# A change to a kernel

A Trainium2 kernel in raw Bass. Each change is traced through the code before it is run; then its result is given, and at the end why.

## The inputs

The reference program's inputs, by name, type and shape:

~~~text
x: float32 [16, 128, 256]
ctx_1024: float32 [16, 128, 128]
fside_BxSx2_0: float32 [16, 128, 2]
L0_xattn_Wq: float32 [256, 256]
L0_xattn_Wkv: float32 [128, 512]
L0_xattn_Wout: float32 [256, 256]
L0_xattn_bout: float32 [256]
L0_ffn_gate_w: float32 [32, 256]
L0_ffn_w_gate_up: float32 [32, 256, 352]
L0_ffn_w_down: float32 [32, 176, 256]
L0_ffn_ws_gate_up: float32 [256, 704]
L0_ffn_ws_down: float32 [352, 256]
~~~

## The kernel

This version passes the check below. Parts that the changes do not touch are left out, as marked.

~~~python
from contextlib import ExitStack
import numpy as np
import concourse.bass as bass
from concourse import mybir
ALU = mybir.AluOpType
ACT = mybir.ActivationFunctionType
AX = mybir.AxisListType
F32 = mybir.dt.float32
F16 = mybir.dt.float16
U32 = mybir.dt.uint32
P = 128
NB, D, DC = 16, 256, 128
NH, HD = 32, 8
QUADS, SLOT = NH // 4, 32
DK = D // P
MAXROW = 3 * HD
HALF = SLOT // 2
SCALE = float(1.0 / np.sqrt(np.float32(HD)))
EPS = 1e-5
TWO_PI = 6.283185
BIG = 12582912.0
NE, INNER, TOPK, CAP = 32, 176, 6, 48
GROUPS, TOPG = 8, 3
SHARED = 2 * INNER
ROUTE_SCALE = 16.0
WUP = 64.0
RESIDENT = 10
IH = INNER // 2
T = NB * P
NPAIR, LANE = NE // 2, 64
GANG = 4
USED = LANE + CAP
FIND = 8
HUGE, USED_UP = 3.0e38, -3.0e38
class Batch:
    def __init__(self, half, par):
        self.half, self.par = half + par // 2, par % 2
# ... lines 38 to 40 left out
def at_least(eng, sem, count):
    if not isinstance(count, int) or count > 0:
        eng.wait_ge(sem, count)
def build(nc, x, ctx_in, pos, wq, wkv, wout, bout, gate_w, w_gu, w_dn, ws_gu, ws_dn, out):
    with ExitStack() as es:
        def keep(name, shape, dt=F32):
            return es.enter_context(nc.sbuf_tensor(name, shape, dt))
        def sem(name):
            return es.enter_context(nc.semaphore(name))
        X = keep("X", [P, NB, D])
        identf = keep("identf", [P, P])
# ... lines 52 to 64 left out
        self.sem = sem
# ... lines 66 to 74 left out
    def load_first(self, eng, pair, part):
        if part < 2:
            eng.dma_start(self.first_gu[:, pair, part], self.pairs_gu[:, pair, part]).then_inc(self.first_in, 16)
        else:
            eng.dma_start(self.first_dn[:, pair], self.pairs_dn[:, pair]).then_inc(self.first_in, 16)
    def load(self, eng, pair):
        place = pair % len(self.gu)
        for e in range(2):
            eng.dma_start(self.gu[place][:, e], self.w_gu[:, 2 * pair + e]).then_inc(self.pair_in[place], 16)
        eng.dma_start(self.dn[place], self.w_dn[:, 2 * pair:2 * pair + 2]).then_inc(self.pair_in[place], 16)
# ... lines 85 to 89 left out
class Ahead:
# ... lines 91 to 98 left out
    def load(self, eng, part, raw):
        gate_w, ws_gu, ws_dn = self.sources
        if part < DK:
            eng.dma_start(raw[:, part, :], ws_gu[part * P:part * P + P]).then_inc(self.wsg_in, 16)
        if part == DK:
            eng.dma_start(self.WSD[:, 0:2, :], ws_dn[0:2 * P].rearrange("(c p) n -> p c n", p=P)).then_inc(self.w2_in, 16)
        if part == DK + 1:
            eng.dma_start(self.WSD[0:SHARED - 2 * P, 2, :], ws_dn[2 * P:SHARED]).then_inc(self.w2_in, 16)
            eng.dma_start(self.gw[:, :], gate_w).then_inc(self.gw_in, 16)
    def split_hi(self, act, raw):
        act.wait_ge(self.wsg_in, 16 * DK)
        act.activation(self.WSG[:, :, 0, :], raw[:, :, :], ACT.Copy, scale=WUP).then_inc(self.wsg_hi, 1)
    def split_lo(self, dve, raw):
        dve.wait_ge(self.wsg_hi, 1)
        dve.scalar_tensor_tensor(out=self.WSG[:, :, 1, :], in0=raw[:, :, :], scalar=WUP, in1=self.WSG[:, :, 0, :],
                                 op0=ALU.mult, op1=ALU.subtract).then_inc(self.wsg_lo, 1)
    PARTS = DK + 2
def attention(nc, sem, X, identf, st2, ring, ahead, x, ctx_in, pos, wq, wkv, wout, bout):
    with ExitStack() as es:
        def sb(name, shape, dt=F32):
            return es.enter_context(nc.sbuf_tensor(name, shape, dt))
        POS = sb("POS", [P, NB, 2])
        WQ = sb("WQ", [P, DK, D])
        WKV = sb("WKV", [P, 2 * D])
        WO = sb("WO", [P, DK, D])
        BO = sb("BO", [P, D])
        identh = sb("identh", [P, P], F16)
        CT = [sb(f"CT{i}", [P, DC]) for i in range(2)]
        xn = sb("xn", [P, D])
        xcT = [sb(f"xcT{i}", [P, 3, P]) for i in range(2)]
        t1 = sb("t1", [P, 2 * D])
        t2 = sb("t2", [P, 2 * D])
        rot = sb("rot", [P, 2 * D])
        tokst = [sb(f"tokst{i}", [P, 2, NH, SLOT], F16) for i in range(2)]
        qst = [sb(f"qst{i}", [P, QUADS, P], F16) for i in range(2)]
        kT = sb("kT", [P, QUADS, P], F16)
        kz = [sb(f"kz{i}", [P, 4, QUADS, P], F16) for i in range(2)]
        V = [sb(f"V{i}", [P, NH * SLOT + SLOT]) for i in range(2)]
# ... lines 137 to 140 left out
        OT = sb("OT", [P, 4, P])
        rec = sb("rec", [P, NH // 2, 2])
        attn = sb("attn", [P, D])
        attnT = sb("attnT", [P, DK, P])
        st1 = sb("st1", [P, NB, 6])
        mv1 = sb("mv1", [P, NB, 2])
        rs1 = sb("rs1", [P, NB, 1])
        nb1 = sb("nb1", [P, NB, 1])
        ang = sb("ang", [P, 2, NB, 2, 2])
        turns = sb("turns", [P, 2, NB, 2, 2])
        raw_wsg = sb("raw_wsg", [P, DK, 2 * SHARED])
        RC = sb("RC", [P, NB, 4, 2])
        RS = sb("RS", [P, NB, 4, 2])
        bank = [es.enter_context(nc.psum_tensor(f"bank{i}", [P, 512], F32)) for i in range(8)]
        SB, STB, OB, M0, M1 = bank[0:2], bank[2:4], bank[4:6], bank[6], bank[7]
        x_in = [sem(f"x_in{i}") for i in range(4)]
        pos_in, w_in, bo_in = sem("pos_in"), sem("w_in"), sem("bo_in")
        ctx_in_s = [sem(f"ctx_in{i}") for i in range(2)]
        consts, consts2, kz_zero = sem("consts"), sem("consts2"), sem("kz_zero")
        mx_zero = sem("mx_zero")
        stat1, mv1_ok, std1, rs1_ok = sem("stat1"), sem("mv1_ok"), sem("std1"), sem("rs1_ok")
        turn_s, sin_s, rope_tab = sem("turn_s"), sem("sin_s"), sem("rope_tab")
        xn_ok, x_biased = sem("xn_ok"), sem("x_biased")
        xcT_mm, xcT_ok = sem("xcT_mm"), sem("xcT_ok")
        qk_mm, rope_ok, tokst_ok = sem("qk_mm"), sem("rope_ok"), sem("tokst_ok")
        rot_ok, hi_ok = ([sem(f"{n}_{w}") for w in "qk"] for n in ("rot_ok", "hi_ok"))
        qstT_mm, kstT_mm, qst_ok, kT_ok = sem("qstT_mm"), sem("kstT_mm"), sem("qst_ok"), sem("kT_ok")
        kz_in = [sem(f"kz_in{i}") for i in range(2)]
# ... lines 169 to 172 left out
        ob_mm, rec_ok, attn_ok = sem("ob_mm"), sem("rec_ok"), sem("attn_ok")
        attnT_mm, attnT_ok, wo_mm, x1_ok, st2_ok = (sem(n) for n in ("attnT_mm", "attnT_ok", "wo_mm", "x1_ok", "st2_ok"))
        xr = x.rearrange("b p d -> p b d")
        def periods(eng, period):
            for n in range(-3, 2):
                period(Batch(n // 2, n % 2))
            with eng.Fori(0, 5) as i:
                for u in range(2):
                    period(Batch(i, 2 + u))
            for n in range(12, NB + 2):
                period(Batch(n // 2, n % 2))
        def inside(b, lo=0, hi=NB - 1):
            return not isinstance(b.n, int) or lo <= b.n <= hi
        def split(eng, m):
            at_least(eng, rope_ok, m.n + 1)
            at_least(eng, tokst_ok, 2 * m.n)
            for w in (1, 0):
                part = slice(w * D, w * D + D)
                eng.tensor_tensor(rot[:, part], t1[:, part], t2[:, part], ALU.add).then_inc(rot_ok[w], 1)
            for w in (1, 0):
                eng.wait_ge(consts2, 6)
                at_least(eng, rot_ok[w], m.n + 1)
                hi = tokst[m.par][:, w, :, 0:HD]
                r = rot[:, w * D:w * D + D].rearrange("p (h d) -> p h d", d=HD)
                eng.tensor_copy(hi, r).then_inc(hi_ok[w], 1)
                eng.wait_ge(consts2, 6)
                at_least(eng, hi_ok[w], m.n + 1)
                a = (2 - w) * HD
                eng.tensor_tensor(tokst[m.par][:, w, :, a:a + HD], r, hi, ALU.subtract)
                a = (1 + w) * HD
                eng.tensor_copy(tokst[m.par][:, w, :, a:a + HD], hi).then_inc(tokst_ok, 1)
        block = es.enter_context(nc.Block())
        @block.sync
        def _(sp):
            sp.dma_start(POS[:, :, :], pos.rearrange("b p a -> p b a")).then_inc(pos_in, 16)
            for c in range(4):
                sp.dma_start(X[:, 4 * c:4 * c + 4, :], xr[:, 4 * c:4 * c + 4, :]).then_inc(x_in[c], 16)
                if c == 0:
                    sp.dma_start(CT[0][:, :], ctx_in[0]).then_inc(ctx_in_s[0], 16)
                    sp.dma_start(WQ[:, :, :], wq.rearrange("(c p) n -> p c n", p=P)).then_inc(w_in, 16)
                    sp.dma_start(WKV[:, :], wkv).then_inc(w_in, 16)
                    sp.dma_start(WO[:, :, :], wout.rearrange("(c p) n -> p c n", p=P)).then_inc(w_in, 16)
                    sp.dma_start(BO[:, :], bout.rearrange("(a n) -> a n", a=1).broadcast_to([P, D])).then_inc(bo_in, 16)
            def period(b):
                m1, m4 = b + 1, b + 4
                if inside(m1):
                    if isinstance(b.n, int) and b.n < 1:
                        sp.wait_ge(kz_zero, 2)
                        sp.wait_ge(kT_ok, m1.n + 1)
                    else:
                        sp.wait_ge(exp_ok, QUADS * b.n)
                    for j in range(4):
                        sp.dma_start(kz[m1.par][32 * j:32 * j + 32, j, :, :],
                                     kT[32 * j:32 * j + 32, :, :]).then_inc(kz_in[m1.par], 16)
                for g in (1, 3, 5, 7):
                    who, half = (b, (g + 3) // 2) if g < 5 else (m1, (g - 5) // 2)
                    if inside(who):
                        k = 4 * who.n + half
                        sp.wait_ge(mxs_ok, k + 1)
                        sp.dma_start(qst[who.par][MAXROW:P:SLOT, 2 * half:2 * half + 2, :],
                                     mxs[half % 2][:, :]).then_inc(mr_in[half % 2], 16)
                    if g == 1 and inside(m4):
                        at_least(sp, xcT_mm, m4.n - 1)
                        sp.wait_ge(consts, 2)
                        sp.dma_start(CT[m4.par][:, :], ctx_in[m4.n]).then_inc(ctx_in_s[m4.par], 16)
            periods(sp, period)
        @block.gpsimd
        def _(pool):
            pool.memset(identf[:, :], 0.0).then_inc(consts, 1)
            pool.memset(identh[:, :], 0.0).then_inc(consts, 1)
            pool.wait_ge(consts, 2)
            for m in (identf, identh):
                pool.affine_select(out=m[:, :], in_=m[:, :], compare_op=ALU.not_equal, fill=1.0, base=0,
                                   pattern=[[-1, P]], channel_multiplier=1).then_inc(consts2, 1)
            for i in range(2):
                pool.memset(tokst[i][:, :, :, MAXROW:SLOT], 0.0).then_inc(consts2, 1)
            pool.wait_ge(consts2, 4)
            for i in range(2):
                pool.memset(tokst[i][:, 1, :, MAXROW:MAXROW + 1], 1.0).then_inc(consts2, 1)
            for i in range(2):
                pool.memset(V[i][:, :], 0.0).then_inc(consts, 1)
            pool.wait_ge(consts, 4)
            for i in range(2):
                pool.memset(Vh[i][:, :, :, HD], 1.0).then_inc(consts, 1)
            pool.memset(ahead.zero[:, :], 0.0).then_inc(ahead.zero_ok, 1)
            def add_bias(m):
                at_least(pool, xn_ok, m.n + 1)
                pool.tensor_tensor(X[:, m.n, :], X[:, m.n, :], BO[:, :], ALU.add).then_inc(x_biased, 1)
            pool.wait_ge(bo_in, 16)
            def period(b):
                if inside(b + 3):
                    add_bias(b + 3)
                    if isinstance(b.n, int) and b.n == -3:
                        for i in range(2):
                            pool.memset(kz[i][:, :, :, :].rearrange("p j q t -> p (j q t)").bitcast(F32), 0.0).then_inc(kz_zero, 1)
                    if not (isinstance(b.n, int) and b.n == -3):
                        split(pool, b + 3)
            periods(pool, period)
        @block.scalar
        def _(act):
            act.wait_ge(turn_s, 5)
            act.activation(ang[:, :, :, :, :], turns[:, :, :, :, :], ACT.Sin, scale=TWO_PI).then_inc(sin_s, 1)
            def std(a, e, k):
                act.wait_ge(mv1_ok, 2 * k + 2)
                act.activation(rs1[:, a:e, 0], nb1[:, a:e, 0], ACT.Sqrt).then_inc(std1, 1)
            std(0, 4, 0)
            def norm(m):
                act.wait_ge(rs1_ok, 2 if isinstance(m.n, int) and m.n < 4 else 4)
                at_least(act, xcT_mm, m.n)
                act.activation(xn[:, :], X[:, m.n, :], ACT.Identity, bias=nb1[:, m.n, :],
                               scale=rs1[:, m.n, :]).then_inc(xn_ok, 1)
            def evac_xcT(m):
                at_least(act, xcT_mm, m.n + 1)
                at_least(act, v_mm, m.n - 1)
                act.copy(xcT[m.par][:, :, :], M1[:, 0:3 * P].rearrange("p (c t) -> p c t", c=3)).then_inc(xcT_ok, 1)
            norm(Batch(0, 0))
            def period(b):
                m1, m2, m3, m4, o = b + 1, b + 2, b + 3, b + 4, b + -1
                for g in range(QUADS):
                    if g == 6 and inside(o):
                        act.wait_ge(attnT_mm, o.n + 1)
                        at_least(act, wo_mm, o.n)
                        act.copy(attnT[:, :, :], OB[o.par][:, D:2 * D].rearrange("p (c t) -> p c t", c=DK)).then_inc(attnT_ok, 1)
                    if inside(b):
                        act.wait_ge(st_mm, QUADS * b.n + g + 1)
                        at_least(act, pv_mm, QUADS * b.n + g - 3)
                        act.activation(pw[g % 4][:, :], STB[g % 2][:, :], ACT.Exp, scale=SCALE).then_inc(exp_ok, 1)
                    if g == 0 and inside(m1):
                        at_least(act, v_mm, m1.n + 1)
                        act.wait_ge(consts, 6)
                        at_least(act, pv_mm, QUADS * b.n)
                        act.copy(Vh[m1.par][:, :, :, 0:HD], M0[:, 0:D].rearrange("p (f h d) -> p f h d", f=2, d=HD)).then_inc(v_ok, 1)
                    if g == 0 and inside(m3):
                        evac_xcT(m3)
                    if g == 1 and inside(o):
                        evac_OT(o)
                    if g == 1 and inside(m1):
                            at_least(act, qstT_mm, m1.n + 1)
                            at_least(act, st_mm, QUADS * b.n)
                            act.copy(qst[m1.par][:, :, :], M0[:, :].bitcast(F16).rearrange("p (q t) -> p q t", q=QUADS)).then_inc(qst_ok, 1)
                    if g == 4 and inside(m4):
                        norm(m4)
                    if g == 4 and isinstance(b.n, int) and b.n == -1:
                        std(4, NB, 1)
                    if g in (1, 4, 6) and not isinstance(b.n, int):
                        ring.load_first(act, b.n - 2, (1, 4, 6).index(g))
                    if g in (3, 6) and isinstance(b.n, int) and 12 <= b.n < 12 + ahead.PARTS // 2:
                        ahead.load(act, 2 * (b.n - 12) + g // 6, raw_wsg)
                    if g == 7 and isinstance(b.n, int) and b.n == 14:
                        ahead.split_hi(act, raw_wsg)
                    if g == 6 and inside(m2):
                        at_least(act, kstT_mm, m2.n + 1)
                        if inside(m1):
                            act.wait_ge(kz_in[m1.par], 64 * (m1.half + 1))
                        act.copy(kT[:, :, :], M0[:, :].bitcast(F16).rearrange("p (q t) -> p q t", q=QUADS)).then_inc(kT_ok, 1)
            def evac_OT(m):
                act.wait_ge(pv_mm, QUADS * m.n + QUADS)
                at_least(act, ob_mm, m.n)
                act.copy(OT[:, :, :], OB[m.par][:, :].rearrange("p (q t) -> p q t", q=4)).then_inc(OT_ok, 1)
            periods(act, period)
        @block.vector
        def _(dve):
            freq = [float(np.float32(10000.0) ** np.float32(-f / 2)) for f in range(2)]
            dve.wait_ge(pos_in, 16)
            for f in range(2):
                for c in range(2):
                    dve.tensor_scalar(turns[:, c, :, :, f], POS[:, :, :], freq[f] / (2 * np.pi), 0.25 * c,
                                      ALU.mult, ALU.add).then_inc(turn_s, 1)
            for i in range(2):
                dve.memset(mx[i][:, :], 0.0).then_inc(mx_zero, 1)
            dve.wait_ge(turn_s, 4)
            dve.tensor_scalar(ang[:, :, :, :, :], turns[:, :, :, :, :], BIG, BIG, ALU.add, ALU.subtract).then_inc(rope_tab, 1)
            dve.wait_ge(rope_tab, 1)
            dve.tensor_tensor(turns[:, :, :, :, :], turns[:, :, :, :, :], ang[:, :, :, :, :], ALU.subtract).then_inc(turn_s, 1)
            def statistics(a, e, k):
                for j in range(a, e):
                    if j % 4 == 0:
                        dve.wait_ge(x_in[j // 4], 16)
                    dve.bn_stats(st1[:, j, :], X[:, j, :]).then_inc(stat1, 1)
                for j in range(a, e):
                    dve.wait_ge(stat1, j + 1)
                    ins = dve.bn_aggr(mv1[:, j, :], st1[:, j, :])
                ins.then_inc(mv1_ok, 1)
                dve.wait_ge(mv1_ok, 2 * k + 1)
                dve.tensor_scalar(nb1[:, a:e, 0], mv1[:, a:e, 1], EPS, None, ALU.add).then_inc(mv1_ok, 1)
                if k == 0:
                    dve.wait_ge(sin_s, 1)
                    sin = ang[:, 0].rearrange("p b a f -> p b (a f)")
                    cos = ang[:, 1].rearrange("p b a f -> p b (a f)")
                    for r in range(2):
                        dve.tensor_copy(RC[:, :, :, r], cos)
                        dve.tensor_scalar(RS[:, :, :, r], sin, -1.0 if r == 0 else 1.0, None, ALU.mult).then_inc(rope_tab, 1)
                dve.wait_ge(std1, k + 1)
                dve.reciprocal(rs1[:, a:e, 0], rs1[:, a:e, 0]).then_inc(rs1_ok, 1)
                dve.wait_ge(rs1_ok, 2 * k + 1)
                dve.scalar_tensor_tensor(out=nb1[:, a:e, 0], in0=mv1[:, a:e, 0], scalar=-1.0, in1=rs1[:, a:e, 0],
                                         op0=ALU.mult, op1=ALU.mult).then_inc(rs1_ok, 1)
            statistics(0, 4, 0)
            dve.wait_ge(mx_zero, 2)
            dve.wait_ge(rope_tab, 3)
            def rope_cos(m):
                at_least(dve, qk_mm, m.n + 1)
                at_least(dve, rot_ok[0], m.n)
                o1 = t1[:, :].rearrange("p (x a) -> p x a", a=8)
                rc = RC[:, m.n].rearrange("p a r -> p (a r)").unsqueeze(1).broadcast_to([P, 2 * NH, 8])
                dve.tensor_tensor(o1, M1[:, :].rearrange("p (x a) -> p x a", a=8), rc, ALU.mult)
            def rope_sin(m):
                qk = M1[:, :].rearrange("p (x a r) -> p x a r", a=4, r=2)
                o2 = t2[:, :].rearrange("p (x a r) -> p x a r", a=4, r=2)
                for r in range(2):
                    rs = RS[:, m.n, :, r].unsqueeze(1).broadcast_to([P, 2 * NH, 4])
                    ins = dve.tensor_tensor(o2[:, :, :, r], qk[:, :, :, 1 - r], rs, ALU.mult)
                ins.then_inc(rope_ok, 1)
            def row_max(m, u):
                dve.wait_ge(s_mm, QUADS * m.n + u + 1)
                if not (isinstance(m.n, int) and 4 * m.n + u // 2 < 2):
                    dve.wait_ge(mxT_mm, 4 * m.n + u // 2 - 1)
                dve.tensor_reduce(mx[u // 2 % 2][:, u % 2:8:2], SB[u % 2][:, :].rearrange("p (j t) -> p j t", j=4),
                                  axis=AX.X, op=ALU.max, negate=True).then_inc(max_ok, 1)
            def evac_max(m, half):
                k = 4 * m.n + half
                dve.wait_ge(mxT_mm, k + 1)
                at_least(dve, mr_in[half % 2], 16 * (2 * m.n + half // 2))
                dve.tensor_copy(mxs[half % 2][:, :], SB[1][0:8, 0:P // 2].bitcast(F16)).then_inc(mxs_ok, 1)
            def normalise(m):
                at_least(dve, ob_mm, m.n + 1)
                ob = OB[m.par][:, :].rearrange("p (x f s) -> p x f s", f=2, s=HALF)
                at_least(dve, attn_ok, m.n)
                dve.reciprocal(rec[:, :, :], ob[:, :, :, HD]).then_inc(rec_ok, 1)
                at_least(dve, attnT_mm, m.n)
                dve.wait_ge(rec_ok, m.n + 1)
                dve.tensor_tensor(attn[:, :].rearrange("p (f x d) -> p x f d", f=2, d=HD), ob[:, :, :, 0:HD],
                                  rec[:, :, :].unsqueeze(3).broadcast_to([P, NH // 2, 2, HD]), ALU.mult).then_inc(attn_ok, 1)
            def add_out(m):
                dve.wait_ge(wo_mm, m.n + 1)
                dve.wait_ge(x_biased, m.n + 1)
                dve.tensor_tensor(X[:, m.n, :], OB[m.par][:, 0:D], X[:, m.n, :], ALU.add).then_inc(x1_ok, 1)
            def statistics2(m):
                dve.wait_ge(x1_ok, m.n + 1)
                dve.wait_ge(rope_tab, 3)
                dve.bn_stats(st2[:, m.n, :], X[:, m.n, :]).then_inc(st2_ok, 1)
            def period(b):
                m1, m3, o, o2 = b + 1, b + 3, b + -1, b + -2
                for g in range(QUADS):
                    if g % 2 == 1:
                        who, half = (b, (g + 3) // 2) if g < 5 else (m1, (g - 5) // 2)
                        if inside(who):
                            evac_max(who, half)
                    who, u = (b, g + 5) if g < 3 else (m1, g - 3)
                    if inside(who):
                        row_max(who, u)
                    if g == 0 and inside(o2):
                        add_out(o2)
                    if g == 1 and inside(o2):
                        statistics2(o2)
                    if g == 3 and inside(m3):
                        rope_cos(m3)
                    if g == 4 and inside(o):
                        normalise(o)
                    if g == 6 and inside(m3):
                        rope_sin(m3)
                    if g == 6 and isinstance(b.n, int) and b.n == -3:
                        split(dve, m3)
                    if g == 6 and isinstance(b.n, int) and b.n == -2:
                        statistics(4, NB, 1)
                    if g == 7 and isinstance(b.n, int) and b.n == 15:
                        ahead.split_lo(dve, raw_wsg)
            periods(dve, period)
        @block.tensor
        def _(pe):
            pe.wait_ge(consts2, 2)
            def transpose_xc(m):
                at_least(pe, xn_ok, m.n + 1)
                pe.wait_ge(ctx_in_s[m.par], 16 * (m.half + 1))
                at_least(pe, rope_ok, m.n)
                for c in range(DK):
                    pe.transpose(M1[:, c * P:c * P + P], xn[:, c * P:c * P + P], identf[:, :])
                pe.transpose(M1[:, DK * P:DK * P + P], CT[m.par][:, :], identf[:, :]).then_inc(xcT_mm, 1)
            def project_k(m):
                at_least(pe, xcT_ok, m.n + 1)
                pe.matmul(M1[:, D:2 * D], xcT[m.par][:, DK, :], WKV[:, 0:D], start=True, stop=True)
            def project_q(m):
                for c in range(DK):
                    ins = pe.matmul(M1[:, 0:D], xcT[m.par][:, c, :], WQ[:, c, :], start=(c == 0), stop=(c == DK - 1))
                ins.then_inc(qk_mm, 1)
            def transpose_q(m):
                at_least(pe, tokst_ok, 2 * m.n + 2)
                at_least(pe, v_ok, m.n + 1)
                for q in range(QUADS):
                    ins = pe.transpose(M0[:, q * 64:q * 64 + 64].bitcast(F16), tokst[m.par][:, 0, 4 * q:4 * q + 4, :], identh[:, :])
                ins.then_inc(qstT_mm, 1)
            def transpose_k(m):
                at_least(pe, tokst_ok, 2 * m.n + 1)
                at_least(pe, qst_ok, m.n)
                for q in range(QUADS):
                    ins = pe.transpose(M0[:, q * 64:q * 64 + 64].bitcast(F16), tokst[m.par][:, 1, 4 * q:4 * q + 4, :], identh[:, :])
                ins.then_inc(kstT_mm, 1)
            def project_v(m):
                at_least(pe, kT_ok, m.n + 1)
                pe.matmul(M0[:, 0:D], xcT[m.par][:, DK, :], WKV[:, D:2 * D], start=True, stop=True).then_inc(v_mm, 1)
            def logits_q(m, u):
                if u == 0:
                    at_least(pe, qst_ok, m.n + 1)
                    pe.wait_ge(kz_in[m.par], 64 * (m.half + 1))
                at_least(pe, max_ok, QUADS * m.n + u - 1)
                if u % 2:
                    at_least(pe, mxs_ok, 4 * m.n + u // 2)
                pe.matmul(SB[u % 2][:, :], qst[m.par][:, u, :], kz[m.par][:, :, u, :], start=True, stop=True).then_inc(s_mm, 1)
# ... lines 481 to 483 left out
            def logits_k(m, g):
# ... lines 485 to 491 left out
                ins.then_inc(st_mm, 1)
            def weigh_values(m, g):
                pe.wait_ge(exp_ok, QUADS * m.n + g + 1)
                if g == 0:
                    at_least(pe, v_ok, m.n + 1)
                    at_least(pe, x1_ok, m.n - 1)
                for j in range(4):
                    a = (4 * g + j) * SLOT
                    ins = pe.matmul(OB[m.par][32 * j:32 * j + 32, (g % 4) * P:(g % 4) * P + P], V[m.par][:, a:a + SLOT],
                                    pw[g % 4][:, j * P:j * P + P], start=(g == 0), stop=(g >= 4), tile_position=(0, 32 * j),
                                    skip_group_check=True)
                ins.then_inc(pv_mm, 1)
            def transpose_outputs(m):
                pe.wait_ge(OT_ok, m.n + 1)
                for q in range(4):
                    ins = pe.transpose(OB[m.par][:, q * P:q * P + P], OT[:, q, :], identf[:, :])
                ins.then_inc(ob_mm, 1)
            def transpose_attn(m):
                pe.wait_ge(attn_ok, m.n + 1)
                for c in range(DK):
                    ins = pe.transpose(OB[m.par][:, D + c * P:D + c * P + P], attn[:, c * P:c * P + P], identf[:, :])
                ins.then_inc(attnT_mm, 1)
            def project_out(m):
                pe.wait_ge(attnT_ok, m.n + 1)
                for c in range(DK):
                    ins = pe.matmul(OB[m.par][:, 0:D], attnT[:, c, :], WO[:, c, :], start=(c == 0), stop=(c == DK - 1))
                ins.then_inc(wo_mm, 1)
            pe.wait_ge(w_in, 48)
            def period(b):
                m1, m2, m3, o = b + 1, b + 2, b + 3, b + -1
                for g in range(QUADS):
                    if inside(b):
                        logits_k(b, g)
                    if g % 2 == 1:
                        who, half = (b, (g + 3) // 2) if g < 5 else (m1, (g - 5) // 2)
                        if inside(who):
                            transpose_max(who, half)
                    who, u = (b, g + 5) if g < 3 else (m1, g - 3)
                    if inside(who):
                        logits_q(who, u)
                    if g == 0 and inside(m1):
                        project_v(m1)
                    if g == 0 and inside(o):
                        for q in range(6, QUADS):
                            weigh_values(o, q)
                    if g in (4, 6) and inside(b):
                        for q in range(3 * g // 2 - 6, 3 * g // 2 - 3):
                            weigh_values(b, q)
                    if g == 0 and inside(m3):
                        transpose_xc(m3)
                    if g == 1 and inside(m1):
                        transpose_q(m1)
                    if g == 1 and inside(m3):
                        project_k(m3)
                    if g == 2 and inside(m3):
                        project_q(m3)
                    if g == 3 and inside(o):
                        transpose_outputs(o)
                    if g == 5 and inside(o):
                        transpose_attn(o)
                    if g == 5 and inside(m2):
                        transpose_k(m2)
                    if g == 7 and inside(o):
                        project_out(o)
            periods(pe, period)
def mixture(nc, sem, X, identf, st2, ring, ahead, out):
    G4, R = 4, CAP // 4
    FC = [(0, 128), (128, 128), (256, SHARED - 256)]
    SPLIT = [(c, a, b) for c in range(DK) for a, b in ((0, 0), (0, 1), (1, 0))]
    AHEAD = 3
    HB = 6
    H_STORED = [16 * len(range(i, NB // 2, HB // 2)) for i in range(HB // 2)]
    ROW = D + NE
    SAME = [sum(GANG - i for i in range(j)) * P for j in range(GANG + 1)]
    YW = 5
    with ExitStack() as es:
        def sb(name, shape, dt=F32):
            return es.enter_context(nc.sbuf_tensor(name, shape, dt))
        table = nc.dram_tensor("table", (T, ROW), F32, kind="Internal").ap()
        gw, WSG, WSD, zero, gw_in, w2_in = ahead.gw, ahead.WSG, ahead.WSD, ahead.zero, ahead.gw_in, ahead.w2_in
        acc = nc.dram_tensor("acc", (T + GANG * P, D), F32, kind="Internal").ap()
# ... lines 573 to 612 left out
        spread = xbT[:, 0, 0:NPAIR * P // 2].bitcast(F16).rearrange("p (k l) -> p k l", k=NPAIR)
# ... lines 614 to 623 left out
        bank = [es.enter_context(nc.psum_tensor(f"mbank{i}", [P, 512], F32)) for i in range(8)]
        GU, TB, LG = bank[0:4], bank[5:7], bank[7]
        DN = bank[4], bank[7]
        XB = bank[5], bank[0], bank[6], bank[1]
        EB, YB, ET = bank[0:2], bank[3:5], bank[5:7]
        ZB = bank[2], bank[7]
# ... lines 630 to 650 left out
        def tiles(k, half=None):
# ... lines 652 to 663 left out
        def _(sp):
            for j in range(NB // 2):
                sp.wait_ge(h_ok, 2 * j + 2)
                i = j % (HB // 2)
                sp.dma_start(table[2 * j * P:2 * j * P + 2 * P, 0:D].rearrange("(b p) d -> p b d", p=P),
                             h[:, 2 * i:2 * i + 2, :]).then_inc(h_in[i], 16)
            sp.wait_ge(ahead.zero_ok, 1)
            sp.dma_start(out[T:T + CAP, :], zero[0:CAP, :]).then_inc(zero_in, 16)
            sp.dma_start(acc[T:T + GANG * P, :].rearrange("(b p) d -> p b d", p=P), zero[:, :].unsqueeze(1).broadcast_to([P, GANG, D])).then_inc(zero_in, 16)
            sp.wait_ge(wt_ok, 1)
            sp.dma_start(table[:, D:ROW].rearrange("(b p) e -> p b e", p=P), wt[:, :, :]).then_inc(wt_in, 16)
            for k in range(4):
                if k == 3:
                    sp.wait_ge(up_mm, 12)
                    ring.load(sp, RESIDENT)
                sp.wait_ge(ro_ok, 4 * k + 4)
                sp.dma_start(acc[512 * k:512 * k + 512, :].rearrange("(b p) d -> p b d", p=P), X[:, 4 * k:4 * k + 4, :]).then_inc(ro_in, 16)
            sp.wait_ge(ro_in, 16 * 4)
            ring.load(sp, RESIDENT + 1)
            for k in range(RESIDENT + 2, NPAIR):
                sp.wait_ge(y_mm, k - RESIDENT - 1)
                ring.load(sp, k)
            for j in range(GANG):
                sp.wait_ge(add_in[j], 16 * (NPAIR // GANG))
            for k in range(4):
                rows = slice(T // 4 * k, T // 4 * k + T // 4)
                sp.dma_start(out[rows, :].rearrange("(p r) d -> p (r d)", p=P), acc[rows, :].rearrange("(p r) d -> p (r d)", p=P)).then_inc(sum_in, 16)
            sp.wait_ge(zero_in, 32)
            sp.wait_ge(sum_in, 64)
# ... lines 693 to 779 left out
            def norm(m):
                at_least(act, hT_mm, m - HB + 1)
                at_least(act, h_in[m % HB // 2], 16 * (m // HB))
                act.activation(h[:, m % HB, :], X[:, m, :], ACT.Identity, bias=nb2[:, m:m + 1],
                               scale=rs2[:, m:m + 1]).then_inc(h_ok, 1)
# ... lines 785 to 1161 left out
_INS = ["x", "ctx_1024", "fside_BxSx2_0", "L0_xattn_Wq", "L0_xattn_Wkv", "L0_xattn_Wout", "L0_xattn_bout",
        "L0_ffn_gate_w", "L0_ffn_w_gate_up", "L0_ffn_w_down", "L0_ffn_ws_gate_up", "L0_ffn_ws_down"]
def kernel(**inputs):
# ... lines 1165 to 1168 left out
    for name in _INS:
        a = np.ascontiguousarray(inputs[name])
        arrays[f"in_{name}"] = a
        args.append(nc.dram_tensor(f"in_{name}", a.shape, F32, kind="ExternalInput").ap())
    out = nc.dram_tensor("out", (T + CAP, D), F32, kind="ExternalOutput").ap()
# ... lines 1174 to 1177 left out
~~~

## The check

Each version is built for the chip and then run in the instruction-level simulator with its race detector on. The run must end, and the outputs must be finite and agree with the reference within bounds. A version can fail by a data race, a semaphore race, a deadlock, NaN or inf, wrong values, a read of memory that it has not written, or a refusal by the build. The simulator fills memory that was never written with NaN and refuses most reads of bytes that still belong to an earlier tile.

## Change 1, to the kernel above

~~~diff
--- before.py
+++ after.py
@@ -12,6 +12,7 @@
 NB, D, DC = 16, 256, 128
 NH, HD = 32, 8
 QUADS, SLOT = NH // 4, 32
+XPART = [0, 1, 6, 11, NB]
 DK = D // P
 MAXROW = 3 * HD
 HALF = SLOT // 2
@@ -129,6 +130,7 @@
         t1 = sb("t1", [P, 2 * D])
         t2 = sb("t2", [P, 2 * D])
         rot = sb("rot", [P, 2 * D])
+        qk = sb("qk", [P, 2 * D])
         tokst = [sb(f"tokst{i}", [P, 2, NH, SLOT], F16) for i in range(2)]
         qst = [sb(f"qst{i}", [P, QUADS, P], F16) for i in range(2)]
         kT = sb("kT", [P, QUADS, P], F16)
@@ -145,6 +147,7 @@
         st1 = sb("st1", [P, NB, 6])
         mv1 = sb("mv1", [P, NB, 2])
         rs1 = sb("rs1", [P, NB, 1])
+        power = sb("power", [P, NB])
         nb1 = sb("nb1", [P, NB, 1])
         ang = sb("ang", [P, 2, NB, 2, 2])
         turns = sb("turns", [P, 2, NB, 2, 2])
@@ -158,11 +161,11 @@
         ctx_in_s = [sem(f"ctx_in{i}") for i in range(2)]
         consts, consts2, kz_zero = sem("consts"), sem("consts2"), sem("kz_zero")
         mx_zero = sem("mx_zero")
-        stat1, mv1_ok, std1, rs1_ok = sem("stat1"), sem("mv1_ok"), sem("std1"), sem("rs1_ok")
+        stat1, mv1_ok, rs1_ok = sem("stat1"), sem("mv1_ok"), sem("rs1_ok")
         turn_s, sin_s, rope_tab = sem("turn_s"), sem("sin_s"), sem("rope_tab")
         xn_ok, x_biased = sem("xn_ok"), sem("x_biased")
         xcT_mm, xcT_ok = sem("xcT_mm"), sem("xcT_ok")
-        qk_mm, rope_ok, tokst_ok = sem("qk_mm"), sem("rope_ok"), sem("tokst_ok")
+        qk_mm, qk_ok, rope_ok, tokst_ok = sem("qk_mm"), sem("qk_ok"), sem("rope_ok"), sem("tokst_ok")
         rot_ok, hi_ok = ([sem(f"{n}_{w}") for w in "qk"] for n in ("rot_ok", "hi_ok"))
         qstT_mm, kstT_mm, qst_ok, kT_ok = sem("qstT_mm"), sem("kstT_mm"), sem("qst_ok"), sem("kT_ok")
         kz_in = [sem(f"kz_in{i}") for i in range(2)]
@@ -183,6 +186,17 @@
                 period(Batch(n // 2, n % 2))
         def inside(b, lo=0, hi=NB - 1):
             return not isinstance(b.n, int) or lo <= b.n <= hi
+        def rope(eng, m, source):
+            at_least(eng, rot_ok[0], m.n)
+            o1 = t1[:, :].rearrange("p (x a) -> p x a", a=8)
+            rc = RC[:, m.n].rearrange("p a r -> p (a r)").unsqueeze(1).broadcast_to([P, 2 * NH, 8])
+            eng.tensor_tensor(o1, source[:, :].rearrange("p (x a) -> p x a", a=8), rc, ALU.mult)
+            pairs = source[:, :].rearrange("p (x a r) -> p x a r", a=4, r=2)
+            o2 = t2[:, :].rearrange("p (x a r) -> p x a r", a=4, r=2)
+            for r in range(2):
+                rs = RS[:, m.n, :, r].unsqueeze(1).broadcast_to([P, 2 * NH, 4])
+                ins = eng.tensor_tensor(o2[:, :, :, r], pairs[:, :, :, 1 - r], rs, ALU.mult)
+            ins.then_inc(rope_ok, 1)
         def split(eng, m):
             at_least(eng, rope_ok, m.n + 1)
             at_least(eng, tokst_ok, 2 * m.n)
@@ -206,13 +220,14 @@
         def _(sp):
             sp.dma_start(POS[:, :, :], pos.rearrange("b p a -> p b a")).then_inc(pos_in, 16)
             for c in range(4):
-                sp.dma_start(X[:, 4 * c:4 * c + 4, :], xr[:, 4 * c:4 * c + 4, :]).then_inc(x_in[c], 16)
+                part = slice(XPART[c], XPART[c + 1])
+                sp.dma_start(X[:, part, :], xr[:, part, :]).then_inc(x_in[c], 16)
                 if c == 0:
                     sp.dma_start(CT[0][:, :], ctx_in[0]).then_inc(ctx_in_s[0], 16)
+                    sp.dma_start(WKV[:, :], wkv).then_inc(w_in, 16)
                     sp.dma_start(WQ[:, :, :], wq.rearrange("(c p) n -> p c n", p=P)).then_inc(w_in, 16)
-                    sp.dma_start(WKV[:, :], wkv).then_inc(w_in, 16)
-                    sp.dma_start(WO[:, :, :], wout.rearrange("(c p) n -> p c n", p=P)).then_inc(w_in, 16)
-                    sp.dma_start(BO[:, :], bout.rearrange("(a n) -> a n", a=1).broadcast_to([P, D])).then_inc(bo_in, 16)
+            sp.dma_start(BO[:, :], bout.rearrange("(a n) -> a n", a=1).broadcast_to([P, D])).then_inc(bo_in, 16)
+            sp.dma_start(WO[:, :, :], wout.rearrange("(c p) n -> p c n", p=P)).then_inc(bo_in, 16)
             def period(b):
                 m1, m4 = b + 1, b + 4
                 if inside(m1):
@@ -258,26 +273,35 @@
             def add_bias(m):
                 at_least(pool, xn_ok, m.n + 1)
                 pool.tensor_tensor(X[:, m.n, :], X[:, m.n, :], BO[:, :], ALU.add).then_inc(x_biased, 1)
-            pool.wait_ge(bo_in, 16)
+            pool.memset(power[:, :], -0.5).then_inc(consts, 1)
+            pool.wait_ge(consts, 7)
+            def spread(a, e, k):
+                pool.wait_ge(mv1_ok, k + 1)
+                pool.tensor_tensor(rs1[:, a:e, 0], nb1[:, a:e, 0], power[:, a:e], ALU.pow).then_inc(rs1_ok, 1)
+            spread(0, 1, 0)
+            spread(1, 4, 1)
+            pool.wait_ge(xn_ok, 1)
+            for i in range(2):
+                pool.memset(kz[i][:, :, :, :].rearrange("p j q t -> p (j q t)").bitcast(F32), 0.0).then_inc(kz_zero, 1)
+            pool.wait_ge(bo_in, 32)
             def period(b):
+                if isinstance(b.n, int) and b.n == -1:
+                    spread(4, NB, 2)
                 if inside(b + 3):
                     add_bias(b + 3)
-                    if isinstance(b.n, int) and b.n == -3:
-                        for i in range(2):
-                            pool.memset(kz[i][:, :, :, :].rearrange("p j q t -> p (j q t)").bitcast(F32), 0.0).then_inc(kz_zero, 1)
                     if not (isinstance(b.n, int) and b.n == -3):
+                        if isinstance(b.n, int) and b.n == -2:
+                            pool.wait_ge(rope_tab, 3)
+                        pool.wait_ge(qk_ok, b.n + 3)
+                        rope(pool, b + 3, qk)
                         split(pool, b + 3)
             periods(pool, period)
         @block.scalar
         def _(act):
             act.wait_ge(turn_s, 5)
             act.activation(ang[:, :, :, :, :], turns[:, :, :, :, :], ACT.Sin, scale=TWO_PI).then_inc(sin_s, 1)
-            def std(a, e, k):
-                act.wait_ge(mv1_ok, 2 * k + 2)
-                act.activation(rs1[:, a:e, 0], nb1[:, a:e, 0], ACT.Sqrt).then_inc(std1, 1)
-            std(0, 4, 0)
             def norm(m):
-                act.wait_ge(rs1_ok, 2 if isinstance(m.n, int) and m.n < 4 else 4)
+                act.wait_ge(rs1_ok, 6 if not isinstance(m.n, int) or m.n > 3 else 4 if m.n else 2)
                 at_least(act, xcT_mm, m.n)
                 act.activation(xn[:, :], X[:, m.n, :], ACT.Identity, bias=nb1[:, m.n, :],
                                scale=rs1[:, m.n, :]).then_inc(xn_ok, 1)
@@ -289,22 +313,26 @@
             def period(b):
                 m1, m2, m3, m4, o = b + 1, b + 2, b + 3, b + 4, b + -1
                 for g in range(QUADS):
-                    if g == 6 and inside(o):
-                        act.wait_ge(attnT_mm, o.n + 1)
-                        at_least(act, wo_mm, o.n)
-                        act.copy(attnT[:, :, :], OB[o.par][:, D:2 * D].rearrange("p (c t) -> p c t", c=DK)).then_inc(attnT_ok, 1)
                     if inside(b):
                         act.wait_ge(st_mm, QUADS * b.n + g + 1)
                         at_least(act, pv_mm, QUADS * b.n + g - 3)
                         act.activation(pw[g % 4][:, :], STB[g % 2][:, :], ACT.Exp, scale=SCALE).then_inc(exp_ok, 1)
                     if g == 0 and inside(m1):
                         at_least(act, v_mm, m1.n + 1)
-                        act.wait_ge(consts, 6)
+                        act.wait_ge(consts, 7)
                         at_least(act, pv_mm, QUADS * b.n)
                         act.copy(Vh[m1.par][:, :, :, 0:HD], M0[:, 0:D].rearrange("p (f h d) -> p f h d", f=2, d=HD)).then_inc(v_ok, 1)
                     if g == 0 and inside(m3):
                         evac_xcT(m3)
-                    if g == 1 and inside(o):
+                    if g == 2 and inside(m3) and not (isinstance(b.n, int) and b.n == -3):
+                        at_least(act, qk_mm, m3.n + 1)
+                        at_least(act, rope_ok, m3.n)
+                        act.copy(qk[:, :], M1[:, :]).then_inc(qk_ok, 1)
+                    if g == 5 and inside(o):
+                        act.wait_ge(attnT_mm, o.n + 1)
+                        at_least(act, wo_mm, o.n)
+                        act.copy(attnT[:, :, :], OB[o.par][:, D:2 * D].rearrange("p (c t) -> p c t", c=DK)).then_inc(attnT_ok, 1)
+                    if g == 0 and inside(o):
                         evac_OT(o)
                     if g == 1 and inside(m1):
                             at_least(act, qstT_mm, m1.n + 1)
@@ -312,19 +340,12 @@
                             act.copy(qst[m1.par][:, :, :], M0[:, :].bitcast(F16).rearrange("p (q t) -> p q t", q=QUADS)).then_inc(qst_ok, 1)
                     if g == 4 and inside(m4):
                         norm(m4)
-                    if g == 4 and isinstance(b.n, int) and b.n == -1:
-                        std(4, NB, 1)
                     if g in (1, 4, 6) and not isinstance(b.n, int):
                         ring.load_first(act, b.n - 2, (1, 4, 6).index(g))
                     if g in (3, 6) and isinstance(b.n, int) and 12 <= b.n < 12 + ahead.PARTS // 2:
                         ahead.load(act, 2 * (b.n - 12) + g // 6, raw_wsg)
                     if g == 7 and isinstance(b.n, int) and b.n == 14:
                         ahead.split_hi(act, raw_wsg)
-                    if g == 6 and inside(m2):
-                        at_least(act, kstT_mm, m2.n + 1)
-                        if inside(m1):
-                            act.wait_ge(kz_in[m1.par], 64 * (m1.half + 1))
-                        act.copy(kT[:, :, :], M0[:, :].bitcast(F16).rearrange("p (q t) -> p q t", q=QUADS)).then_inc(kT_ok, 1)
             def evac_OT(m):
                 act.wait_ge(pv_mm, QUADS * m.n + QUADS)
                 at_least(act, ob_mm, m.n)
@@ -346,43 +367,30 @@
             dve.tensor_tensor(turns[:, :, :, :, :], turns[:, :, :, :, :], ang[:, :, :, :, :], ALU.subtract).then_inc(turn_s, 1)
             def statistics(a, e, k):
                 for j in range(a, e):
-                    if j % 4 == 0:
-                        dve.wait_ge(x_in[j // 4], 16)
+                    if j in XPART:
+                        dve.wait_ge(x_in[XPART.index(j)], 16)
                     dve.bn_stats(st1[:, j, :], X[:, j, :]).then_inc(stat1, 1)
                 for j in range(a, e):
-                    dve.wait_ge(stat1, j + 1)
+                    dve.wait_ge(stat1, j + k + 1)
                     ins = dve.bn_aggr(mv1[:, j, :], st1[:, j, :])
-                ins.then_inc(mv1_ok, 1)
-                dve.wait_ge(mv1_ok, 2 * k + 1)
+                ins.then_inc(stat1, 1)
+                dve.wait_ge(stat1, e + k + 1)
                 dve.tensor_scalar(nb1[:, a:e, 0], mv1[:, a:e, 1], EPS, None, ALU.add).then_inc(mv1_ok, 1)
-                if k == 0:
-                    dve.wait_ge(sin_s, 1)
-                    sin = ang[:, 0].rearrange("p b a f -> p b (a f)")
-                    cos = ang[:, 1].rearrange("p b a f -> p b (a f)")
-                    for r in range(2):
-                        dve.tensor_copy(RC[:, :, :, r], cos)
-                        dve.tensor_scalar(RS[:, :, :, r], sin, -1.0 if r == 0 else 1.0, None, ALU.mult).then_inc(rope_tab, 1)
-                dve.wait_ge(std1, k + 1)
-                dve.reciprocal(rs1[:, a:e, 0], rs1[:, a:e, 0]).then_inc(rs1_ok, 1)
+            def factors(a, e, k):
                 dve.wait_ge(rs1_ok, 2 * k + 1)
                 dve.scalar_tensor_tensor(out=nb1[:, a:e, 0], in0=mv1[:, a:e, 0], scalar=-1.0, in1=rs1[:, a:e, 0],
                                          op0=ALU.mult, op1=ALU.mult).then_inc(rs1_ok, 1)
-            statistics(0, 4, 0)
+            statistics(0, 1, 0)
+            factors(0, 1, 0)
+            dve.wait_ge(sin_s, 1)
+            sin = ang[:, 0].rearrange("p b a f -> p b (a f)")
+            cos = ang[:, 1].rearrange("p b a f -> p b (a f)")
+            for r in range(2):
+                dve.tensor_copy(RC[:, :, :, r], cos)
+                dve.tensor_scalar(RS[:, :, :, r], sin, -1.0 if r == 0 else 1.0, None, ALU.mult).then_inc(rope_tab, 1)
+            statistics(1, 4, 1)
             dve.wait_ge(mx_zero, 2)
             dve.wait_ge(rope_tab, 3)
-            def rope_cos(m):
-                at_least(dve, qk_mm, m.n + 1)
-                at_least(dve, rot_ok[0], m.n)
-                o1 = t1[:, :].rearrange("p (x a) -> p x a", a=8)
-                rc = RC[:, m.n].rearrange("p a r -> p (a r)").unsqueeze(1).broadcast_to([P, 2 * NH, 8])
-                dve.tensor_tensor(o1, M1[:, :].rearrange("p (x a) -> p x a", a=8), rc, ALU.mult)
-            def rope_sin(m):
-                qk = M1[:, :].rearrange("p (x a r) -> p x a r", a=4, r=2)
-                o2 = t2[:, :].rearrange("p (x a r) -> p x a r", a=4, r=2)
-                for r in range(2):
-                    rs = RS[:, m.n, :, r].unsqueeze(1).broadcast_to([P, 2 * NH, 4])
-                    ins = dve.tensor_tensor(o2[:, :, :, r], qk[:, :, :, 1 - r], rs, ALU.mult)
-                ins.then_inc(rope_ok, 1)
             def row_max(m, u):
                 dve.wait_ge(s_mm, QUADS * m.n + u + 1)
                 if not (isinstance(m.n, int) and 4 * m.n + u // 2 < 2):
@@ -394,15 +402,17 @@
                 dve.wait_ge(mxT_mm, k + 1)
                 at_least(dve, mr_in[half % 2], 16 * (2 * m.n + half // 2))
                 dve.tensor_copy(mxs[half % 2][:, :], SB[1][0:8, 0:P // 2].bitcast(F16)).then_inc(mxs_ok, 1)
-            def normalise(m):
-                at_least(dve, ob_mm, m.n + 1)
+            def normalise(m, part):
                 ob = OB[m.par][:, :].rearrange("p (x f s) -> p x f s", f=2, s=HALF)
-                at_least(dve, attn_ok, m.n)
-                dve.reciprocal(rec[:, :, :], ob[:, :, :, HD]).then_inc(rec_ok, 1)
-                at_least(dve, attnT_mm, m.n)
-                dve.wait_ge(rec_ok, m.n + 1)
-                dve.tensor_tensor(attn[:, :].rearrange("p (f x d) -> p x f d", f=2, d=HD), ob[:, :, :, 0:HD],
-                                  rec[:, :, :].unsqueeze(3).broadcast_to([P, NH // 2, 2, HD]), ALU.mult).then_inc(attn_ok, 1)
+                if part == 0:
+                    at_least(dve, ob_mm, m.n + 1)
+                    at_least(dve, attn_ok, m.n)
+                    dve.reciprocal(rec[:, :, :], ob[:, :, :, HD]).then_inc(rec_ok, 1)
+                else:
+                    at_least(dve, attnT_mm, m.n)
+                    dve.wait_ge(rec_ok, m.n + 1)
+                    dve.tensor_tensor(attn[:, :].rearrange("p (f x d) -> p x f d", f=2, d=HD), ob[:, :, :, 0:HD],
+                                      rec[:, :, :].unsqueeze(3).broadcast_to([P, NH // 2, 2, HD]), ALU.mult).then_inc(attn_ok, 1)
             def add_out(m):
                 dve.wait_ge(wo_mm, m.n + 1)
                 dve.wait_ge(x_biased, m.n + 1)
@@ -411,9 +421,16 @@
                 dve.wait_ge(x1_ok, m.n + 1)
                 dve.wait_ge(rope_tab, 3)
                 dve.bn_stats(st2[:, m.n, :], X[:, m.n, :]).then_inc(st2_ok, 1)
+            def evac_kT(m):
+                at_least(dve, kstT_mm, m.n + 1)
+                if inside(m + -1):
+                    dve.wait_ge(kz_in[(m + -1).par], 64 * ((m + -1).half + 1))
+                dve.tensor_copy(kT[:, :, :], M0[:, :].bitcast(F16).rearrange("p (q t) -> p q t", q=QUADS)).then_inc(kT_ok, 1)
             def period(b):
-                m1, m3, o, o2 = b + 1, b + 3, b + -1, b + -2
+                m1, m2, m3, o, o2 = b + 1, b + 2, b + 3, b + -1, b + -2
                 for g in range(QUADS):
+                    if g == 0 and inside(o2):
+                        add_out(o2)
                     if g % 2 == 1:
                         who, half = (b, (g + 3) // 2) if g < 5 else (m1, (g - 5) // 2)
                         if inside(who):
@@ -421,20 +438,20 @@
                     who, u = (b, g + 5) if g < 3 else (m1, g - 3)
                     if inside(who):
                         row_max(who, u)
-                    if g == 0 and inside(o2):
-                        add_out(o2)
                     if g == 1 and inside(o2):
                         statistics2(o2)
-                    if g == 3 and inside(m3):
-                        rope_cos(m3)
-                    if g == 4 and inside(o):
-                        normalise(o)
-                    if g == 6 and inside(m3):
-                        rope_sin(m3)
-                    if g == 6 and isinstance(b.n, int) and b.n == -3:
+                    if g in (3, 4) and inside(o):
+                        normalise(o, g - 3)
+                    if g == 6 and inside(m2):
+                        evac_kT(m2)
+                    if g == 3 and isinstance(b.n, int) and b.n == -3:
+                        dve.wait_ge(qk_mm, 1)
+                        rope(dve, m3, M1)
+                        factors(1, 4, 1)
                         split(dve, m3)
-                    if g == 6 and isinstance(b.n, int) and b.n == -2:
-                        statistics(4, NB, 1)
+                    if g == 7 and isinstance(b.n, int) and b.n == -2:
+                        statistics(4, NB, 2)
+                        factors(4, NB, 2)
                     if g == 7 and isinstance(b.n, int) and b.n == 15:
                         ahead.split_lo(dve, raw_wsg)
             periods(dve, period)
@@ -444,7 +461,9 @@
             def transpose_xc(m):
                 at_least(pe, xn_ok, m.n + 1)
                 pe.wait_ge(ctx_in_s[m.par], 16 * (m.half + 1))
-                at_least(pe, rope_ok, m.n)
+                at_least(pe, qk_ok, m.n - 1)
+                if isinstance(m.n, int) and m.n == 1:
+                    pe.wait_ge(rope_ok, 1)
                 for c in range(DK):
                     pe.transpose(M1[:, c * P:c * P + P], xn[:, c * P:c * P + P], identf[:, :])
                 pe.transpose(M1[:, DK * P:DK * P + P], CT[m.par][:, :], identf[:, :]).then_inc(xcT_mm, 1)
@@ -513,10 +532,15 @@
                 ins.then_inc(attnT_mm, 1)
             def project_out(m):
                 pe.wait_ge(attnT_ok, m.n + 1)
+                if isinstance(m.n, int) and m.n == 0:
+                    pe.wait_ge(bo_in, 32)
                 for c in range(DK):
                     ins = pe.matmul(OB[m.par][:, 0:D], attnT[:, c, :], WO[:, c, :], start=(c == 0), stop=(c == DK - 1))
                 ins.then_inc(wo_mm, 1)
-            pe.wait_ge(w_in, 48)
+            def keep_warm(n):
+                for i in range(n):
+                    pe.matmul(OB[1][:, 0:2 * P], identh[:, :], identf[:, :].bitcast(F16), start=True, stop=True)
+            keep_warm(30)
             def period(b):
                 m1, m2, m3, o = b + 1, b + 2, b + 3, b + -1
                 for g in range(QUADS):
@@ -531,25 +555,30 @@
                         logits_q(who, u)
                     if g == 0 and inside(m1):
                         project_v(m1)
-                    if g == 0 and inside(o):
-                        for q in range(6, QUADS):
-                            weigh_values(o, q)
-                    if g in (4, 6) and inside(b):
-                        for q in range(3 * g // 2 - 6, 3 * g // 2 - 3):
-                            weigh_values(b, q)
                     if g == 0 and inside(m3):
                         transpose_xc(m3)
+                        if isinstance(b.n, int) and b.n == -3:
+                            keep_warm(4)
+                            pe.wait_ge(w_in, 32)
+                    if g == 0 and inside(o):
+                        for q in range(4, QUADS):
+                            weigh_values(o, q)
+                    if g == 4 and inside(b):
+                        for q in range(4):
+                            weigh_values(b, q)
                     if g == 1 and inside(m1):
                         transpose_q(m1)
                     if g == 1 and inside(m3):
                         project_k(m3)
                     if g == 2 and inside(m3):
                         project_q(m3)
+                        if isinstance(b.n, int) and b.n < -1:
+                            keep_warm(12 if b.n == -3 else 6)
                     if g == 3 and inside(o):
                         transpose_outputs(o)
                     if g == 5 and inside(o):
                         transpose_attn(o)
-                    if g == 5 and inside(m2):
+                    if g == 6 and inside(m2):
                         transpose_k(m2)
                     if g == 7 and inside(o):
                         project_out(o)
~~~

### Trace

1. Hunks in order.
 - `XPART` regroups the four X loads.
 - New SBUF tensors: `qk` (2048 B per partition) and `power` (64 B).
 - `std1` goes and `qk_ok` comes.
 - `rope(eng, m, source)` replaces `rope_cos` and `rope_sin`.
 - SP: WKV, WQ on `w_in` (32), BO, WO on `bo_in` (32).
 - Pool: `power` memset, `spread`, kz memsets moved, rope of batches 1 to 15 from `qk`.
 - Act: Sqrt and the kT copy removed, `consts` 7, M1 copied to `qk` at g 2, attnT at g 5, evac_OT at g 0.
 - DVE: statistics in three parts, `factors`, `evac_kT`, split `normalise`, earlier `add_out`.
 - PE: new waits in `transpose_xc`, `keep_warm` into OB[1], `weigh_values` regrouped, `transpose_k` at g 6.

2. `stat1` counts. Part (0,1,0): bn_stats gives 1, wait 1, bn_aggr gives 2, wait 2. Part (1,4,1): 3, 4, 5; waits `j + k + 1` = 3, 4, 5; then 6, wait 6. Part (4,16,2): 7 to 18, waits 7 to 18; then 19, wait 16+2+1 = 19. Loads: j=0, 1, 6, 11 wait x_in 0 to 3, and tiles 4 and 5 belong to x_in[1], waited for at j=1. The counts agree.

3. `rs1_ok` now has two incrementing engines. Pool spread(0) makes 1; DVE factors(0) waits 1 and makes 2. Can Pool's spread(1) come before that 2? It waits `mv1_ok` 2, which DVE increments behind factors(0) in its FIFO. Then 3 (Pool), 4 (factors(1)), and spread(2) waits `mv1_ok` 3, issued in DVE period -2, behind factors(1). Then 5 and 6. Act waits 2 for batch 0, 4 for 1 to 3, 6 after. The nb1 overwrite waits for Pool's read through 2k+1 = 1, 3, 5.

4. `consts`: 2, 4 after V, 6 after Vh, 7 after `power`; Pool waits 7 before reading `power`, and Act waits 7 before writing Vh. `power` holds -0.5, so rs1 = (var+eps)^-0.5. All operands are in SBUF. The Trainium skill does not say whether GpSimd has this pow; no printed line refuses it.

5. Startup cycle? Pool waits `xn_ok` 1, from Act norm(0), which needs rs1_ok 2 from DVE; Pool has passed spread(0) by then. spread(1) needs DVE statistics(1), behind `sin_s`, which needs only Act's first instruction. kz memsets then give kz_zero 2, which SP waits for at b=-1 and 0. DVE b=-3, g 3 waits qk_mm 1: PE transposes batch 0, Act evacuates xcT, PE projects. Act norm(1) waits rs1_ok 4 from factors(1) there. DVE b=-2, g 7 waits rs1_ok 5; Pool reaches spread(2) after rope and split of batch 1, needing qk_ok 1 from Act at b=-2, g 2. That needs qk_mm 2 and no later DVE work. No cycle.

6. `qk` and M1. Batch 1 makes qk_ok 1; Pool waits `b.n + 3` = 1 at b=-2. Batch 7: b=4, waits 7, the seventh copy. Batch 15: 15. Act overwrites `qk` only at `rope_ok` >= m, so rope(m-1) has read it. PE transpose_xc(m) waits qk_ok m-1, the copy of batch m-1; batch 1 waits rope_ok 1 because DVE read M1 directly. Pool never touches PSUM, since its source is `qk`. RC and RS: `pool.wait_ge(rope_tab, 3)` precedes the first Pool read.

7. t1, t2 and rot cross from DVE to Pool at batch 1. `at_least(eng, rot_ok[0], m.n)` covers t1 and t2, the w=0 sum being last; split's tokst_ok 2 covers rot. tokst[par] against PE's transpose_q(m-2): qk_ok m needs qk_mm m+1, and project_q(m) sits at g 2 behind transpose_q(m-2) at g 1 of the same PE period; PE matmuls finish in order. rope_ok increment 2 comes after 1, since Act waited rope_ok 1 before qk_ok 1.

8. kT left Act. SP in the steady branch waits only `exp_ok` 8b, then reads kT of batch b+1. Formerly the kT copy preceded exp(b-1,7) on Act; is anything left ordering DVE's copy before this DMA? exp_ok alone does not. SP, however, ended period b-1 with its g=7 wait, mxs_ok 4b+2, for evac_max(b,1). DVE issues that at g 7, after evac_kT(b+1) at g 6. For b=1: mxs_ok 6, behind evac_kT(2). For b=7: mxs_ok 30, behind evac_kT(8). For b=14: mxs_ok 58, behind evac_kT(15). With DVE strict FIFO, as the Trainium skill's TensorE page states of its queue, and in-order operation, this carries the write. For b<1 SP waits kT_ok explicitly.

9. The reverse hazard: `evac_kT(m)` waits kz_in of m-1 at 64*(half+1); m=0 skips it through `inside`. M0 is chained: v_ok, qst_ok, kstT_mm, kT_ok, then project_v.

10. `weigh_values` regrouped. Quads 0 to 3 issue at g 4, quads 4 to 7 at g 0 of the next period. exp(b,4) needs pv_mm 8b+1, quad 0 at g 4; PE reaches it needing exp_ok 8b+1 to 8b+4 from Act g 0 to 3. exp(b,0) needs pv_mm 8b-3, quad 4 of the previous batch, behind project_v and transpose_xc(m3), whose waits come from period b-1. The V copy's pv_mm 8b is met at the same g 0. No cycle. Does a start=True enter the bank between quads 3 and 4? The intervening transposes and project_out use the other parity. The PSUM page's zero region is one bank, so these bits survive.

11. Output chain: evac_OT g 0, transpose_outputs g 3, reciprocal g 3, product g 4, transpose_attn g 5, attnT g 5, project_out g 7, add_out next g 0. Waits OT_ok, ob_mm, rec_ok, attn_ok, attnT_mm, attnT_ok, wo_mm remain. weigh(b,0) waits x1_ok b-1, given by DVE at g 0. Engines on one OB bank stay ordered.

12. `keep_warm`: identh and bitcast identf are [128,128] and [128,256] F16, finite (1.0's high half reads 1.875), written before consts2 2. Output is 256 fp32 in OB[1], one bank, at b<=-2. Its first real writer is weigh_values(1,0) at b=1, start=True on every quadrant, which clears the bits. Nobody reads OB[1] before.

13. Weights: project_k follows `pe.wait_ge(w_in, 32)`, both loads; project_out(0) waits bo_in 32, as does Pool before BO. Both waits ask for the full total.

14. Left out: logits_k, transpose_max, ring sizes; growth is about 2 KiB and the space total cannot be formed. Weighing: no fault is found. The riskiest new access is SP's DMA read of kT after DVE's copy, closed by `sp.wait_ge(mxs_ok, k + 1)` at g=7 of the previous period. Remaining doubt lies in Pool's pow and the unseen space. The forecast is a pass.

Verdict before the run: it passes the check (chance of passing: 82 in 100).

### Result

The version passed the check.

## Why change 1 passed

A near version failed with a data race:

~~~text
RaceCondition: Single-core race (core 0)
READ(power) without proper synchronization with prior op WRITE(power) which is Pool instruction #19, but this READ is only synchronized with Pool instructions through #16.
Prior Instruction I-269 :  PL Memset out=[dt.float32@power_set:[[16, 128], [1, 16]]] mode=Const constant=3204448256  update:S[consts]++1
Current Instruction I-272 :  PL TensorTensor wait:S[mv1_ok]>=1 out=[dt.float32@rs1_set:[[16, 128], [1, 1]]] in=[dt.float32@nb1_set:[[16, 128], [1, 1]], dt.float32@power_set:[[16, 128], [1, 1]]] op=AluOpType.pow  update:S[rs1_ok]++1
~~~

From that version to this one:

~~~diff
--- before.py
+++ after.py
@@ -275,5 +275,5 @@
                 pool.tensor_tensor(X[:, m.n, :], X[:, m.n, :], BO[:, :], ALU.add).then_inc(x_biased, 1)
             pool.memset(power[:, :], -0.5).then_inc(consts, 1)
-            pool.wait_ge(consts, 5)
+            pool.wait_ge(consts, 7)
             def spread(a, e, k):
                 pool.wait_ge(mv1_ok, k + 1)
~~~

The easiest place to break is the new exponent tile. `pool.memset(power[:, :], -0.5).then_inc(consts, 1)` is followed by `spread(0, 1, 0)`, whose `ALU.pow` reads `power`. `consts` stands at 2 after the identity memsets, 4 after `V` and 6 after `Vh`, so `power` is the 7th increment. `pool.wait_ge(consts, 7)` is the first value that includes it.

The near version waited for 5, a count already met by the first `Vh` memset. The message says so: the write of `power` is Pool instruction #19, while the read "is only synchronized with Pool instructions through #16". Three writes lie beyond #16: the second `Vh` memset, `ahead.zero` and `power`. The other wait on the reader, `S[mv1_ok]>=1`, comes from DVE and orders nothing on Pool.

The deciding rule comes from the message: Pool program order alone does not count as completion. The GPSIMD page warns of the same for a read of partitions that another core wrote. Here write and read both start at partition 0, so each core reads its own partitions. Whether the near version would give stale values on trn2 is not run.

The trace in hindsight. The forecast was right. Step 4 decided it, counting `consts` as 2, 4, 6 and then 7 before `power` is read, which is the line the near version had wrong. Step 14 ranked the `kT` DMA as the riskiest access. The near version broke at `power` instead, but step 4 had closed that place. The `kT` closure in step 8 recounts correctly: `mxs_ok` 6, 30 and 58, each behind the matching `evac_kT`. The result settles, for the checker, the open doubts over `ALU.pow` on Pool and over space. Step 14 names `logits_k` and `transpose_max` as left out; the no-cycle claim of step 10 could not see the waits inside them, and the pass settles that too for the checker.

To carry over. When a new constant tile on Pool shares a counting semaphore with earlier memsets, count every increment up to the tile's own write and check that the wait before its first read, even on Pool itself, reaches that count.
